# A change to a kernel

A Trainium2 kernel in raw Bass. Each change is traced through the code before it is run; then its result is given, and at the end why.

## The inputs

The reference program's inputs, by name, type and shape:

~~~text
x: float32 [8, 128, 128]
ctx_1024: float32 [8, 128, 128]
L0_xattn_wqg: float32 [128]
L0_xattn_bqg: float32 [128]
L0_xattn_wkg: float32 [128]
L0_xattn_bkg: float32 [128]
L0_xattn_wvg: float32 [128]
L0_xattn_bvg: float32 [128]
L0_xattn_wql: float32 [128]
L0_xattn_bql: float32 [128]
L0_xattn_wkl: float32 [128]
L0_xattn_bkl: float32 [128]
L0_xattn_wvl: float32 [128]
L0_xattn_bvl: float32 [128]
L0_xattn_wp: float32 [128]
L0_xattn_bp: float32 [128]
L0_ffn_router_w: float32 [8, 128]
L0_ffn_w1_w: float32 [8, 512, 128]
L0_ffn_w1_b: float32 [8, 512]
L0_ffn_w2_w: float32 [8, 128, 512]
L0_ffn_w2_b: float32 [8, 128]
L0_ffn_wg_w: float32 [8, 512, 128]
L0_ffn_wg_b: float32 [8, 512]
~~~

## The kernel

This version passes the check below. Parts that the changes do not touch are left out, as marked.

~~~python
from contextlib import ExitStack
import concourse.bass as bass
from concourse import mybir
F32 = mybir.dt.float32
F32R = mybir.dt.float32r
BF16 = mybir.dt.bfloat16
F16 = mybir.dt.float16
I32 = mybir.dt.int32
ALU = mybir.AluOpType
ACT = mybir.ActivationFunctionType
AX = mybir.AxisListType.X
P = 128
B = 8
D = 128
H = 4
HD = D // H
E = 8
F = 512
FC = F // P
K = 2
W3 = 2 * F + FC * D
BW = 2 * F + D
SMALL = 8 * HD + 5 + E + E * BW // P
PAIRS = K * B * P
T = (PAIRS + E * (P - 1)) // P
SCALE = float(D) ** -0.5
EPS = 1e-5
XG = 4
GN = 2
GB = B // GN
PARTS = 3
def program(nc, x, ctxn, ctxT, small_pack, bp_row, wpack, out):
    with ExitStack() as st:
        def sb(name, shape, dt=F32):
            return st.enter_context(nc.sbuf_tensor(name, shape, dt))
        def sem(name):
            return st.enter_context(nc.semaphore(name))
        def dram(name, shape, dt=F32):
            return nc.dram_tensor(name, shape, dt, kind="Internal").ap()
# ... lines 40 to 45 left out
        before = sb("before", [P, P], BF16)
# ... lines 47 to 49 left out
        tile_no = sb("tile_no", [P, T])
        lane_no = sb("lane_no", [P, P], F16)
        src_id = sb("src_id", [P, K, B])
        pad_row = sb("pad_row", [P, T])
        rank_no = sb("rank_no", [P, E])
        row_no = sb("row_no", [P, 1], I32)
        pick = sb("pick", [P, E, P], BF16)
        minus_half = sb("minus_half", [P, B])
        xs = sb("xs", [P, B, D])
        CW = D + 1
        cc = sb("cc", [P, B * (CW + P)])
# ... lines 61 to 63 left out
        row = small[:, 0:8 * HD].rearrange("p (a g j) -> p a g j", a=4, g=2)
        col = small[:, 8 * HD:8 * HD + 5]
# ... lines 66 to 70 left out
        stats = sb("stats", [P, B, 6])
        mean = sb("mean", [P, B])
        half = sb("half", [P, B])
        var = sb("var", [P, B])
        rstd = sb("rstd", [P, B])
        wqk = sb("wqk", [D, 2, HD])
        wqb = sb("wqb", [D, 2, HD])
        bqk = sb("bqk", [D, 2, HD])
        bqb = sb("bqb", [D, 2, HD])
        csum = sb("csum", [D, B, HD])
        gsel = sb("gsel", [D, B, HD])
        xsum = sb("xsum", [D, B])
        nmr = sb("nmr", [P, B])
        uq = sb("uq", [D, GN, 2, GB, HD])
        t2 = sb("t2", [D, GN, 2, GB, HD])
        s = sb("s", [D, GN, 2, GB, HD])
        smax = sb("smax", [D, GN, 2 * GB])
        rsum = sb("rsum", [D, GN, 2 * GB])
        mv = sb("mv", [D, GN, 2, GB, HD])
        mr = sb("mr", [D, GN, 2, GB, HD])
        mrT = sb("mrT", [D, GN, 2, GB, HD])
        blk = sb("blk", [D, GN, 2, GB, D])
# ... lines 93 to 106 left out
        slot_i = sb("slot_i", [P, K * B], I32)
        tile_i = sb("tile_i", [P, K * B], I32)
        lane_i = sb("lane_i", [P, K * B], I32)
# ... lines 110 to 117 left out
        in_tile = sb("in_tile", [P, K * B, T])
        tile_rhs = sb("tile_rhs", [P, K * B, 2, T], F16)
        lane_lhs = sb("lane_lhs", [P, K * B, P], F16)
# ... lines 121 to 123 left out
        src_i = sb("src_i", [P, T], I32)
# ... lines 125 to 141 left out
        ps = st.enter_context(nc.psum_tensor("ps", [P, 8, 512], F32))
        G = [ps[:, 2 * g:2 * g + 2, 0:2 * CW].rearrange("p k (b d) -> p k b d", d=CW) for g in range(GN)]
        CSUM = ps[:, 4:6, :].rearrange("p k (b d) -> p (k b) d", d=D)
        ATT = [ps[:, 6 + g, :].rearrange("p (b d) -> p b d", d=D) for g in range(GN)]
        XN2T = [ps[:, g, :].rearrange("p (b d) -> p b d", d=D) for g in range(GN)]
        LOGIT = [ps[:, 2 + g, 0:GB * E].rearrange("p (b e) -> p b e", e=E) for g in range(GN)]
        PLACE = ps[:, 4, 0:(B + 1) * E].rearrange("p (b e) -> p b e", e=E)
        INV = ps[:, 5, 0:2 * T].rearrange("p (c t) -> p c t", t=T)
# ... lines 150 to 162 left out
        consts = sem("consts"); ones_col = sem("ones_col"); blk_zero = sem("blk_zero"); pick_done = sem("pick_done")
        factors = sem("factors"); csum_ps = sem("csum_ps"); csum_sb = sem("csum_sb")
        uq_done = sem("uq_done")
        var_done = sem("var_done"); rstd_done = sem("rstd_done"); nmr_done = sem("nmr_done")
        xn_dve = sem("xn_dve"); xn_act = sem("xn_act")
        g_ps = sem("g_ps"); g_act = sem("g_act"); xsum_sb = sem("xsum_sb"); t2_done = sem("t2_done")
        s_done = sem("s_done"); exp_done = sem("exp_done"); attn_done = sem("attn_done")
        r_done = sem("r_done"); mrT_done = sem("mrT_done"); blk_act = sem("blk_act"); blk_dve = sem("blk_dve")
        att_ps = sem("att_ps"); xn2_dve = sem("xn2_dve"); xn2_act = sem("xn2_act"); tokens_out = sem("tokens_out")
        x1_done = sem("x1_done")
        xn2T_ps = sem("xn2T_ps"); xn2T_sb = sem("xn2T_sb"); logit_ps = sem("logit_ps")
        logit_sb = sem("logit_sb"); pexp_done = sem("pexp_done")
        chosen_done = sem("chosen_done"); place_ps = sem("place_ps"); experts_done = sem("experts_done")
        lane_done = sem("lane_done"); in_tile_done = sem("in_tile_done"); tile_rhs_act = sem("tile_rhs_act"); tile_rhs_done = sem("tile_rhs_done")
        lane_dve = sem("lane_dve"); lane_pool = sem("lane_pool")
        inv_ps = sem("inv_ps"); src_done = sem("src_done"); dst_done = sem("dst_done")
        gathered = [sem(f"gathered{i}") for i in range(XG)]
        scattered = [sem("scattered0"), sem("scattered1")]
        xT_ps = sem("xT_ps"); xT_hi_done = sem("xT_hi_done"); xT_lo_done = sem("xT_lo_done")
        gate_ps = sem("gate_ps"); up_ps = sem("up_ps"); act_done = sem("act_done"); hid_done = sem("hid_done")
        hT_ps = sem("hT_ps"); hT_hi_done = sem("hT_hi_done"); hT_lo_done = sem("hT_lo_done")
        y_ps = sem("y_ps"); y_done = sem("y_done")
        res_in = [sem(f"res_in{i}") for i in range(4)]
        fin_done = sem("fin_done"); out_done = sem("out_done")
        N_CONST = 10
        LANES_POOL = 3
        DVE_LOWS = (1, 3, 5, 7)
        def chunks(a):
            return a.rearrange("p (c d) -> p c d", d=D)
        def low_gate_up(eng, e):
            eng.wait_ge(w_hi_done, e + 1)
            return eng.tensor_tensor(w_lo[:, e, :], w_lo[:, e, :].bitcast(F32), w_hi[:, e, :].bitcast(F32), ALU.subtract)
        def low_down(eng, e):
            eng.wait_ge(w_hi_done, e + 1)
            return eng.tensor_tensor(w_down[:, e, :, 1, :], w_down[:, e, :, 1, :].bitcast(F32),
                                     w_down[:, e, :, 0, :].bitcast(F32), ALU.subtract)
        UNROLL = XG
        HEAD = 4
        TAIL = HEAD + (T - 1 - HEAD) // UNROLL * UNROLL
        def real(t):
            return not isinstance(t, int) or 0 <= t < T
        def again(t):
            return not isinstance(t, int) or t >= 2
        def pipeline(eng, turn):
            for s in range(-2, HEAD):
                turn(s, s % UNROLL, s % 2)
            with eng.Fori(HEAD, TAIL, UNROLL) as s:
                for i in range(UNROLL):
                    turn(s + i, i, i % 2)
            for s in range(TAIL, T + 2):
                turn(s, s % UNROLL, s % 2)
        block = st.enter_context(nc.Block())
        @block.sync
        def _(sp):
# ... lines 217 to 229 left out
            for g in range(GN):
                sp.wait_ge(xn2_dve, GB // 2 * (g + 1))
                sp.wait_ge(xn2_act, GB // 2 * (g + 1))
                gs = slice(g * GB, (g + 1) * GB)
                sp.dma_start(tokens[:, gs, :], xn2[:, gs, :]).then_inc(tokens_out, 16)
            sp.wait_ge(scattered[0], 16 * ((T + 1) // 2))
            sp.wait_ge(scattered[1], 16 * (T // 2))
# ... lines 237 to 244 left out
        def _(pool):
            done = [0]
            def step(ins):
                done[0] += 1
                ins.then_inc(pool_step, 1)
                pool.wait_ge(pool_step, done[0])
            def count(ap, pattern, base=0, per_row=0):
                pool.iota(ap, pattern, base=base, channel_multiplier=per_row,
                          allow_small_or_imprecise_dtypes=True).then_inc(consts, 1)
            pool.memset(ones[:], 1.0).then_inc(ones_col, 1)
            pool.memset(cn[:, :, D:CW], 1.0).then_inc(ones_col, 1)
            pool.memset(minus_half[:], -0.5)
            pool.memset(lower_p[:], float(P))
            pool.memset(before[:], 1.0)
            step(pool.memset(lower[:], 1.0))
            pool.affine_select(out=before[:], in_=before[:], compare_op=ALU.is_gt, fill=0.0, base=0,
                               pattern=[[1, P]], channel_multiplier=-1).then_inc(consts, 1)
            for a in (lower, lower_p):
                pool.affine_select(out=a[:], in_=a[:], compare_op=ALU.is_gt, fill=0.0, base=0,
                                   pattern=[[1, E], [-1, E]], channel_multiplier=0).then_inc(consts, 1)
            pool.iota(row_no[:], [[0, 1]], base=0, channel_multiplier=1).then_inc(ones_col, 1)
            pool.memset(ones_bf[:], 1.0).then_inc(ones_col, 1)
            count(tile_edge[:], [[P, T]])
            count(tile_no[:], [[1, T]])
# ... lines 269 to 271 left out
            pool.affine_select(out=ident[:], in_=ident[:], compare_op=ALU.not_equal, fill=1.0, base=0,
                               pattern=[[-1, P]], channel_multiplier=1).then_inc(consts, 1)
            count(pad_row[:], [[P, T]], base=PAIRS + 1, per_row=1)
            count(rank_no[:], [[-1, E]], base=E)
            def low(e):
                low_gate_up(pool, e)
                low_down(pool, e).then_inc(w_lo_pool, 1)
            def inverse_root(n):
                g = n % GN
                pool.wait_ge(var_done, n + 1)
                gs = slice(g * GB, (g + 1) * GB)
                pool.tensor_tensor(rstd[:, gs], var[:, gs], minus_half[:, gs], ALU.pow).then_inc(rstd_done, 1)
            inverse_root(0)
            inverse_root(1)
            pool.wait_ge(factors, 2)
            pool.wait_ge(csum_sb, 4)
            for g in range(GN):
                cs = csum[:, g * GB:(g + 1) * GB].unsqueeze(1).to_broadcast([D, 2, GB, HD])
                step(pool.tensor_tensor(uq[:, g], cs, bqk[:].unsqueeze(2).to_broadcast([D, 2, GB, HD]), ALU.mult))
                pool.tensor_tensor(uq[:, g], uq[:, g], bqb[:].unsqueeze(2).to_broadcast([D, 2, GB, HD]),
                                   ALU.add).then_inc(uq_done, 1)
            for g in range(GN):
                pool.wait_ge(xsum_sb, g + 1)
                gs = slice(g * GB, (g + 1) * GB)
                pool.tensor_tensor(t2[:, g], xsum[:, gs].unsqueeze(1).unsqueeze(3).to_broadcast([D, 2, GB, HD]),
                                   wqb[:].unsqueeze(2).to_broadcast([D, 2, GB, HD]), ALU.mult).then_inc(t2_done, 1)
            for g in range(GN):
                pool.wait_ge(attn_done, g + 1)
                step(pool.tensor_tensor(t2[:, g], s[:, g], row[:, 3].unsqueeze(2).to_broadcast([D, 2, GB, HD]), ALU.mult))
                pool.tensor_tensor(mr[:, g, 1], t2[:, g, 0], t2[:, g, 1], ALU.add).then_inc(r_done, 1)
            low(0)
            low(2)
            inverse_root(2)
            inverse_root(3)
            low(4)
            low(6)
            pool.wait_ge(lane_done, 1)
            for m in range(K * B - LANES_POOL, K * B):
                pool.tensor_scalar(lane_lhs[:, m, :], lane_no[:], lane_i[:, m:m + 1], None, ALU.is_equal).then_inc(lane_pool, 1)
            def gather(t):
                if t >= XG:
                    pool.wait_ge(xT_ps, t + 1 - XG)
                pool.indirect_dma_start(xg[:, t % XG, :], None, tokens_dram,
                                        bass.IndirectOffsetOnAxis(ap=src_i[:, t:t + 1], axis=0)).then_inc(gathered[t % XG], 16)
            def scatter(t):
                pool.wait_ge(y_done, t + 1)
                pool.indirect_dma_start(results_dram, bass.IndirectOffsetOnAxis(ap=dst_i[:, t:t + 1], axis=0),
                                        y[:, t % 2, :], None).then_inc(scattered[t % 2], 16)
            pool.wait_ge(src_done, 1)
            pool.wait_ge(tokens_out, 32)
            for t in range(XG):
# ... lines 323 to 331 left out
        def _(sc):
            sc.dma_start(xs[:, GB:B, :], x[GB:B].rearrange("b n d -> n b d")).then_inc(x_in[1], 16)
            sc.dma_start(small[:], small_pack).then_inc(small_in, 16)
            sc.dma_start(bp[:], bp_row).then_inc(bp_in, 16)
            def high(e):
                sc.wait_ge(w_in[e], 32)
                sc.copy(w_hi[:, e, :], w_lo[:, e, :].bitcast(F32))
                sc.copy(w_down[:, e, :, 0, :], w_down[:, e, :, 1, :].bitcast(F32)).then_inc(w_hi_done, 1)
            def normed(src, dst, g, n, dst_done):
                sc.wait_ge(nmr_done, n + 1)
                for b in range(g * GB + 1, (g + 1) * GB, 2):
                    sc.activation(dst[:, b, :], src[:, b, :], ACT.Identity, bias=nmr[:, b:b + 1],
                                  scale=rstd[:, b:b + 1]).then_inc(dst_done, 1)
            for g in range(GN):
                normed(xs, xn, g, g, xn_act)
            sc.wait_ge(csum_ps, 2)
            for h in range(H):
                hs = slice(h * HD, (h + 1) * HD)
                sc.copy(csum[hs], CSUM[hs, :, hs]).then_inc(csum_sb, 1)
            high(0)
            for g in range(GN):
                sc.wait_ge(xsum_sb, g + 1)
                for h in (2, 3):
                    hs = slice(h * HD, (h + 1) * HD)
                    sc.copy(gsel[hs, g * GB:(g + 1) * GB].rearrange("p (k b) j -> p k b j", k=2),
                            G[g][hs, :, :, hs]).then_inc(g_act, 1)
            high(1)
            for g in range(GN):
                sc.wait_ge(s_done, g + 1)
                sc.activation(s[:, g], s[:, g], ACT.Exp, scale=SCALE).then_inc(exp_done, 1)
            high(2)
            for g in range(GN):
                sc.wait_ge(mrT_done, g + 1)
                sc.wait_ge(blk_zero, 1)
                for h in (2, 3):
                    hs = slice(h * HD, (h + 1) * HD)
                    sc.copy(blk[hs, g, :, :, hs].rearrange("p m b d -> p (m b) d"),
                            mrT[hs, g].rearrange("p m b d -> p (m b) d")).then_inc(blk_act, 1)
            for e in range(3, E):
                high(e)
            for g in range(GN):
                gs = slice(g * GB, (g + 1) * GB)
                normed(x1, xn2, g, GN + g, xn2_act)
                sc.wait_ge(xn2T_ps, GB * (g + 1))
                sc.copy(xn2T[:, gs, :], XN2T[g]).then_inc(xn2T_sb, 1)
            for g in range(GN):
                gs = slice(g * GB, (g + 1) * GB)
                sc.wait_ge(logit_sb, g + 1)
                sc.activation(prob[:, gs], logit[:, gs], ACT.Exp).then_inc(pexp_done, 1)
            sc.activation(act[:, 0, 0:1], minus_half[:, 0:1], ACT.Gelu)
            sc.wait_ge(in_tile_done, 1)
            for k in range(K):
                sc.mul(tile_rhs[:, k * B:(k + 1) * B, 1, :], in_tile[:, k * B:(k + 1) * B], k + 1.0).then_inc(tile_rhs_act, 1)
            def turn(s, i, q):
                if real(s):
# ... lines 387 to 407 left out
        def _(v):
            done = [0]
            def mark(ins):
                done[0] += 1
                ins.then_inc(dve_step, 1)
                return done[0]
            def after(n):
                v.wait_ge(dve_step, n)
            def step(ins):
                after(mark(ins))
            def both(op):
                for g in range(GN):
                    if last[g]:
                        after(last[g])
                    last[g] = mark(op(g))
            last = [0] * GN
            def part(a, g):
                return a[:, g * GB:(g + 1) * GB]
            def stats_of(src, g):
                for b in range(g * GB, (g + 1) * GB):
                    last[g] = mark(v.bn_stats(stats[:, b, :], src[:, b, :]))
            def variance(gs, n):
                st = [stats[:, g * GB:(g + 1) * GB, :] for g in range(GN)]
                for g in gs:
                    after(last[g])
                    mark(v.tensor_tensor(part(half, g), st[g][:, :, 1], st[g][:, :, 4], ALU.subtract))
                    mark(v.tensor_tensor(part(mean, g), st[g][:, :, 1], st[g][:, :, 4], ALU.add))
                    last[g] = mark(v.tensor_tensor(part(var, g), st[g][:, :, 2], st[g][:, :, 5], ALU.add))
                for g in gs:
                    after(last[g])
                    last[g] = mark(v.scalar_tensor_tensor(out=part(half, g), in0=part(half, g), scalar=D / 4.0,
                                                          in1=part(half, g), op0=ALU.mult, op1=ALU.mult))
                for g in gs:
                    after(last[g])
                    last[g] = mark(v.tensor_tensor(part(var, g), part(var, g), part(half, g), ALU.add))
                for g in gs:
                    after(last[g])
                    v.tensor_scalar(part(var, g), part(var, g), 1.0 / D, EPS, ALU.mult, ALU.add).then_inc(var_done, 1)
                    last[g] = mark(v.tensor_scalar(part(mean, g), part(mean, g), 0.5, None, ALU.mult))
            def normed(src, dst, g, n, dst_done):
                v.wait_ge(rstd_done, n + 1)
                after(last[g])
                v.scalar_tensor_tensor(out=part(nmr, g), in0=part(mean, g), scalar=-1.0, in1=part(rstd, g),
                                       op0=ALU.mult, op1=ALU.mult).then_inc(nmr_done, 1)
                for b in range(g * GB, (g + 1) * GB, 2):
                    v.tensor_scalar(dst[:, b, :], src[:, b, :], mean[:, b:b + 1], rstd[:, b:b + 1],
                                    ALU.subtract, ALU.mult).then_inc(dst_done, 1)
            def low(e):
                low_gate_up(v, e)
                low_down(v, e).then_inc(w_lo_dve, 1)
            v.memset(b_rows[:].bitcast(I32), 0).then_inc(brow_zero, 1)
            v.memset(blk[:].rearrange("p g m b d -> p (g m b d)"), 0.0).then_inc(blk_zero, 1)
# ... lines 460 to 464 left out
            variance((0, 1), 0)
            def factor(dst_, a, c, f):
                for m in range(2):
                    ins = v.tensor_scalar(dst_[:, m, :], row[:, a, m, :], col[:, c + m:c + m + 1], f, ALU.mult, ALU.mult)
                ins.then_inc(factors, 1)
            v.wait_ge(small_in, 16)
            factor(bqk, 0, 2, 1.0)
            factor(bqb, 1, 2, float(P))
            for g in range(GN):
                normed(xs, xn, g, g, xn_dve)
            factor(wqk, 0, 0, 1.0)
            factor(wqb, 1, 0, 1.0)
            step(v.tensor_copy(b_part[:, 0], b_raw[:]))
            step(v.tensor_tensor(b_rest[:, 0], b_raw[:], b_part[:, 0], ALU.subtract))
            step(v.tensor_copy(b_part[:, 1], b_rest[:, 0]))
            step(v.tensor_tensor(b_rest[:, 1], b_rest[:, 0], b_part[:, 1], ALU.subtract))
            v.tensor_copy(b_part[:, 2], b_rest[:, 1]).then_inc(b_split, 1)
            def by_head(a):
                return a.unsqueeze(2).to_broadcast([D, 2, GB, HD])
            def flat(a, g):
                return a[:, g].rearrange("p m b j -> p (m b) j")
            def over(a, g):
                return a[:, g].unsqueeze(2).to_broadcast([D, 2 * GB, HD])
            for g in range(GN):
                v.wait_ge(g_ps, GB * (g + 1))
                v.tensor_copy(part(xsum, g).rearrange("p (k b) -> p k b", k=2), G[g][:, :, :, D]).then_inc(xsum_sb, 1)
                for h in (0, 1):
                    hs = slice(h * HD, (h + 1) * HD)
                    last[g] = mark(v.tensor_copy(gsel[hs, g * GB:(g + 1) * GB].rearrange("p (k b) j -> p k b j", k=2),
                                                 G[g][hs, :, :, hs]))
            def scores(g):
                v.wait_ge(g_act, 2 * (g + 1))
                return v.tensor_tensor(s[:, g], part(gsel, g).unsqueeze(1).to_broadcast([D, 2, GB, HD]), by_head(wqk[:]), ALU.mult)
            v.wait_ge(factors, 4)
            both(scores)
            def ctx_part(g):
                v.wait_ge(uq_done, g + 1)
                return v.tensor_tensor(s[:, g], s[:, g], uq[:, g], ALU.add)
            both(ctx_part)
            def sum_part(g):
                v.wait_ge(t2_done, g + 1)
                return v.tensor_tensor(s[:, g], s[:, g], t2[:, g], ALU.add)
            both(sum_part)
            both(lambda g: v.tensor_reduce(smax[:, g], flat(s, g), AX, ALU.max))
            for g in range(GN):
                after(last[g])
                v.tensor_tensor(flat(s, g), flat(s, g), over(smax, g), ALU.subtract).then_inc(s_done, 1)
            low(DVE_LOWS[0])
            def total(g):
                v.wait_ge(exp_done, g + 1)
                return v.tensor_reduce(rsum[:, g], flat(s, g), AX, ALU.add)
            both(total)
            both(lambda g: v.reciprocal(rsum[:, g], rsum[:, g]))
            both(lambda g: v.tensor_scalar(rsum[:, g], rsum[:, g], col[:, 4:5], 2.0, ALU.mult, ALU.mult))
            for g in range(GN):
                after(last[g])
                v.tensor_tensor(flat(s, g), flat(s, g), over(rsum, g), ALU.mult).then_inc(attn_done, 1)
            for g in range(GN):
                v.wait_ge(attn_done, g + 1)
                last[g] = mark(v.tensor_tensor(mv[:, g], s[:, g], by_head(row[:, 2]), ALU.mult))
            both(lambda g: v.tensor_tensor(mr[:, g, 0], mv[:, g, 0], mv[:, g, 1], ALU.add))
            for g in range(GN):
                v.wait_ge(r_done, g + 1)
                after(last[g])
                v.transpose(mrT[:, g].rearrange("p m b j -> p (m b j)"),
                            mr[:, g].rearrange("p m b j -> p (m b j)")).then_inc(mrT_done, 1)
            v.wait_ge(blk_zero, 1)
            for g in range(GN):
                v.wait_ge(mrT_done, g + 1)
                for h in (0, 1):
                    hs = slice(h * HD, (h + 1) * HD)
                    v.tensor_copy(blk[hs, g, :, :, hs].rearrange("p m b d -> p (m b) d"),
                                  mrT[hs, g].rearrange("p m b d -> p (m b) d")).then_inc(blk_dve, 1)
            v.wait_ge(ones_col, 4)
            step(v.tensor_scalar(row_no[:], row_no[:], E - 1, None, ALU.bitwise_and))
            v.wait_ge(consts, 7)
            v.tensor_scalar(pick[:], tile_no[:, 0:E].unsqueeze(2).to_broadcast([P, E, P]), row_no[:, 0:1], None,
                            ALU.is_equal).then_inc(pick_done, 1)
            for g in range(GN):
                v.wait_ge(att_ps, g + 1)
                v.tensor_tensor(part(x1, g), part(xs, g), ATT[g], ALU.add).then_inc(x1_done, 1)
                v.wait_ge(x1_done, g + 1)
                stats_of(x1, g)
                variance((g,), GN)
            for g in range(GN):
                normed(x1, xn2, g, GN + g, xn2_dve)
            low(DVE_LOWS[1])
            low(DVE_LOWS[2])
            v.wait_ge(consts, N_CONST)
            for g in range(GN):
                v.wait_ge(logit_ps, g + 1)
                last[g] = mark(v.tensor_reduce(part(lmax, g), LOGIT[g], AX, ALU.max))
            for g in range(GN):
                after(last[g])
                v.tensor_tensor(part(logit, g), LOGIT[g], part(lmax, g).unsqueeze(2).to_broadcast([P, GB, E]),
                                ALU.subtract).then_inc(logit_sb, 1)
            ranks = rank_no[:].unsqueeze(1).to_broadcast([P, GB, E])
            def wide(a, g):
                return part(a, g).unsqueeze(2).to_broadcast([P, GB, E])
# ... lines 564 to 576 left out
            for g in range(GN):
                after(last[g])
                v.tensor_tensor(part(chosen, g), part(mask[:, 0], g), part(mask[:, 1], g), ALU.add).then_inc(chosen_done, 1)
            for g in range(GN):
                v.wait_ge(pexp_done, g + 1)
                last[g] = mark(v.tensor_reduce(part(psum_e, g), part(prob, g), AX, ALU.add))
            v.wait_ge(place_ps, 1)
            step(v.tensor_tensor(cmp[:], PLACE[:, B, :].unsqueeze(2).to_broadcast([P, E, B]),
                                 tile_edge[:, 0:B].unsqueeze(1).to_broadcast([P, E, B]), ALU.is_gt))
            step(v.tensor_reduce(ntile[:], cmp[:], AX, ALU.add))
            step(v.tensor_tensor(cmp[:], lower_p[:], ntile[:].unsqueeze(1).to_broadcast([P, E, E]), ALU.mult))
            step(v.tensor_reduce(first[:], cmp[:], AX, ALU.add))
            step(v.tensor_tensor(place[:], PLACE[:, 0:B, :], first[:].unsqueeze(1).to_broadcast([P, B, E]), ALU.add))
            step(v.tensor_tensor(prod[:], mask[:], place[:].unsqueeze(1).to_broadcast([P, K, B, E]), ALU.mult))
            with nc.allow_low_precision(reason="whole numbers under 2^24"):
                step(v.tensor_reduce(slot_i[:].rearrange("p (k b) -> p k b", k=K), prod[:], AX, ALU.add))
            v.tensor_scalar(lane_i[:], slot_i[:], P - 1, None, ALU.bitwise_and).then_inc(lane_done, 1)
            step(v.tensor_scalar(tile_i[:], slot_i[:], 7, None, ALU.logical_shift_right))
            v.tensor_tensor(in_tile[:], tile_i[:].unsqueeze(2).to_broadcast([P, K * B, T]),
                            tile_no[:].unsqueeze(1).to_broadcast([P, K * B, T]), ALU.is_equal).then_inc(in_tile_done, 1)
            v.wait_ge(in_tile_done, 1)
            v.tensor_tensor(tile_rhs[:, :, 0, :], in_tile[:],
                            src_id[:].rearrange("p k b -> p (k b)").unsqueeze(2).to_broadcast([P, K * B, T]),
                            ALU.mult).then_inc(tile_rhs_done, 1)
            v.wait_ge(lane_done, 1)
            for m in range(K * B - LANES_POOL):
                v.tensor_scalar(lane_lhs[:, m, :], lane_no[:], lane_i[:, m:m + 1], None, ALU.is_equal).then_inc(lane_dve, 1)
            step(v.scalar_tensor_tensor(out=past[:], in0=ntile[:], scalar=float(P), in1=first[:], op0=ALU.mult, op1=ALU.add))
            step(v.tensor_tensor(cmp_t[:], tile_edge[:].unsqueeze(2).to_broadcast([P, T, E]),
                                 past[:].unsqueeze(1).to_broadcast([P, T, E]), ALU.is_ge))
            step(v.tensor_reduce(expert[:], cmp_t[:], AX, ALU.add))
            v.tensor_scalar(expert_i[:, 0:T], expert[:], E - 1.0, None, ALU.min).then_inc(experts_done, 1)
            v.wait_ge(inv_ps, 1)
            v.tensor_copy(src_i[:], INV[:, 0, :]).then_inc(src_done, 1)
            step(v.tensor_copy(dst[:], INV[:, 1, :]))
            mark(v.scalar_tensor_tensor(out=pad[:], in0=dst[:], scalar=0.0, in1=pad_row[:], op0=ALU.is_equal, op1=ALU.mult))
            step(v.scalar_tensor_tensor(out=dst[:], in0=INV[:, 0, :], scalar=2.0, in1=dst[:], op0=ALU.mult, op1=ALU.add))
            step(v.tensor_tensor(dst[:], dst[:], pad[:], ALU.add))
            v.tensor_scalar(dst_i[:], dst[:], 1.0, None, ALU.subtract).then_inc(dst_done, 1)
            low(DVE_LOWS[3])
            step(v.reciprocal(psum_e[:], psum_e[:]))
            step(v.tensor_tensor(prob[:], prob[:], psum_e[:].unsqueeze(2).to_broadcast([P, B, E]), ALU.mult))
            step(v.tensor_tensor(gated[:], mask[:], prob[:].unsqueeze(1).to_broadcast([P, K, B, E]), ALU.mult))
            gates = mark(v.tensor_reduce(gate[:], gated[:], AX, ALU.add))
            def turn(s, i, q):
                if real(s):
                    v.wait_ge(up_ps, s + 1)
                    v.wait_ge(act_done, s + 1)
                    if again(s):
                        v.wait_ge(hT_ps, s - 1)
                    v.tensor_tensor(hid[:, q, :], pU[q], act[:, q, :], ALU.mult).then_inc(hid_done, 1)
                if real(s - 1):
                    v.wait_ge(hT_hi_done, s)
# ... lines 630 to 638 left out
                if real(s - 2):
                    v.wait_ge(y_ps, s - 1)
                    if again(s - 2):
                        v.wait_ge(scattered[q], (s - 2 - q) * 8)
                    v.tensor_reduce(y[:, q, :], pY.rearrange("p (c d) -> p d c", c=2), AX, ALU.add).then_inc(y_done, 1)
            pipeline(v, turn)
            after(gates)
# ... lines 646 to 656 left out
        def _(pe):
            def warm(n, bank):
                for _ in range(n):
                    pe.matmul(ps[:, bank, :], ones_bf[:], ones_bf[:].unsqueeze(1).to_broadcast([P, 4, P]), start=True, stop=True)
            pe.wait_ge(ones_col, 4)
            warm(8, 6)
            pe.wait_ge(ones_col, 4)
            pe.wait_ge(c_in, 16)
            for i in range(2):
# ... lines 666 to 675 left out
            pe.wait_ge(s_done, 1)
            warm(16, 4)
            for g in range(GN):
                pe.wait_ge(blk_dve, 2 * (g + 1))
                pe.wait_ge(blk_act, 2 * (g + 1))
                pe.matmul(ps[:, 6 + g, :], ones[:], blk[:, g, 1].rearrange("p b d -> p (b d)"), start=False, stop=False)
                for b in range(GB):
                    mm = pe.matmul(ATT[g][:, b, :], cT[:, g * GB + b, :], blk[:, g, 0, b, :], start=False, stop=(b == GB - 1))
                mm.then_inc(att_ps, 1)
            warm(8, 4)
            pe.wait_ge(consts, N_CONST)
            for g in range(GN):
                for b in range(g * GB, (g + 1) * GB):
                    pe.wait_ge((xn2_dve, xn2_act)[b % 2], b // 2 + 1)
                    pe.transpose(XN2T[g][:, b % GB, :], xn2[:, b, :], ident[:]).then_inc(xn2T_ps, 1)
            for g in range(GN):
                pe.wait_ge(xn2T_sb, g + 1)
                for b in range(GB):
                    mm = pe.matmul(LOGIT[g][:, b, :], xn2T[:, g * GB + b, :], rw[:], start=True, stop=True)
                mm.then_inc(logit_ps, 1)
            pe.wait_ge(chosen_done, GN)
            pe.matmul(PLACE, before[:], chosen[:], start=True, stop=False)
            for b in range(B):
                mm = pe.matmul(PLACE[:, b + 1:B + 1, :], ones_bf[:],
                               chosen[:, b, :].unsqueeze(1).to_broadcast([P, B - b, E]), start=False, stop=(b == B - 1))
            mm.then_inc(place_ps, 1)
            pe.wait_ge(x1_done, GN)
            warm(10, 7)
            pe.wait_ge(tile_rhs_done, 1)
            pe.wait_ge(tile_rhs_act, K)
            order = list(range(K * B - LANES_POOL)) + list(range(K * B - LANES_POOL, K * B))
            for m in order:
                if m < K * B - LANES_POOL:
                    pe.wait_ge(lane_dve, m + 1)
                else:
                    pe.wait_ge(lane_pool, m + 1 - (K * B - LANES_POOL))
                mm = pe.matmul(INV, lane_lhs[:, m, :], tile_rhs[:, m], start=(m == order[0]), stop=(m == order[-1]))
            mm.then_inc(inv_ps, 1)
            warm(12, 7)
            pe.wait_ge(experts_done, 1)
            pe.wait_ge(brow_in, 16)
            pe.wait_ge(pick_done, 1)
            pe.wait_ge(w_lo_pool, E - len(DVE_LOWS))
            pe.wait_ge(w_lo_dve, len(DVE_LOWS))
            def expert_of(t):
                return nc.values_load(expert_i[0:1, bass.ds(t, 1)], engines=(mybir.EngineType.PE,), min_val=0, max_val=E - 1,
                                      skip_runtime_bounds_check_because="a count of at most E, cut to E - 1")
            def turn(s, i, q):
                e_down = expert_of(s - 2) if real(s - 2) else None
                if real(s - 1):
# ... lines 726 to 728 left out
                    for c in range(FC):
                        mm = pe.transpose(pH[1 - q][:, c, :], hid[:, 1 - q, c * P:(c + 1) * P], ident[:])
                    mm.then_inc(hT_ps, 1)
                if real(s - 2):
                    e = e_down
# ... lines 734 to 739 left out
                    for c in range(FC):
                        pe.matmul(pY[:, 0:D], hT_lo[:, q, c, :], w_down[:, e, c, 0, :], start=False, stop=False)
                    pe.matmul(pY[:, 0:D], pick[:, e, :], b_rows[:, 2 * F:BW], start=False, stop=True).then_inc(y_ps, 1)
                if real(s + 2):
                    x = (i + 2) % XG
# ... lines 745 to 759 left out
def kernel(**inputs):
# ... lines 761 to 778 left out
    args = [nc.dram_tensor(k, v.shape, F32, kind="ExternalInput").ap() for k, v in arrays.items()]
    out = nc.dram_tensor("out", (B, P, D), F32, kind="ExternalOutput").ap()
# ... lines 781 to 784 left out
~~~

## The check

Each version is built for the chip and then run in the instruction-level simulator with its race detector on. The run must end, and the outputs must be finite and agree with the reference within bounds. A version can fail by a data race, a semaphore race, a deadlock, NaN or inf, wrong values, a read of memory that it has not written, or a refusal by the build. The simulator fills memory that was never written with NaN and refuses most reads of bytes that still belong to an earlier tile.

## Change 1, to the kernel above

~~~diff
--- before.py
+++ after.py
@@ -74,9 +74,9 @@
         var = sb("var", [P, B])
         rstd = sb("rstd", [P, B])
         wqk = sb("wqk", [D, 2, HD])
-        wqb = sb("wqb", [D, 2, HD])
         bqk = sb("bqk", [D, 2, HD])
-        bqb = sb("bqb", [D, 2, HD])
+        bq_sum = sb("bq_sum", [D, 2])
+        qsum = sb("qsum", [D, 2, B])
         csum = sb("csum", [D, B, HD])
         gsel = sb("gsel", [D, B, HD])
         xsum = sb("xsum", [D, B])
@@ -173,8 +173,7 @@
         xn2T_ps = sem("xn2T_ps"); xn2T_sb = sem("xn2T_sb"); logit_ps = sem("logit_ps")
         logit_sb = sem("logit_sb"); pexp_done = sem("pexp_done")
         chosen_done = sem("chosen_done"); place_ps = sem("place_ps"); experts_done = sem("experts_done")
-        lane_done = sem("lane_done"); in_tile_done = sem("in_tile_done"); tile_rhs_act = sem("tile_rhs_act"); tile_rhs_done = sem("tile_rhs_done")
-        lane_dve = sem("lane_dve"); lane_pool = sem("lane_pool")
+        lane_done = sem("lane_done"); tile_done = sem("tile_done"); in_tile_done = sem("in_tile_done"); tile_rhs_act = sem("tile_rhs_act"); tile_rhs_done = sem("tile_rhs_done")
         inv_ps = sem("inv_ps"); src_done = sem("src_done"); dst_done = sem("dst_done")
         gathered = [sem(f"gathered{i}") for i in range(XG)]
         scattered = [sem("scattered0"), sem("scattered1")]
@@ -185,8 +184,7 @@
         res_in = [sem(f"res_in{i}") for i in range(4)]
         fin_done = sem("fin_done"); out_done = sem("out_done")
         N_CONST = 10
-        LANES_POOL = 3
-        DVE_LOWS = (1, 3, 5, 7)
+        DVE_LOWS = (6, 7)
         def chunks(a):
             return a.rearrange("p (c d) -> p c d", d=D)
         def low_gate_up(eng, e):
@@ -283,31 +281,34 @@
                 pool.tensor_tensor(rstd[:, gs], var[:, gs], minus_half[:, gs], ALU.pow).then_inc(rstd_done, 1)
             inverse_root(0)
             inverse_root(1)
-            pool.wait_ge(factors, 2)
+            pool.wait_ge(factors, 1)
             pool.wait_ge(csum_sb, 4)
             for g in range(GN):
                 cs = csum[:, g * GB:(g + 1) * GB].unsqueeze(1).to_broadcast([D, 2, GB, HD])
-                step(pool.tensor_tensor(uq[:, g], cs, bqk[:].unsqueeze(2).to_broadcast([D, 2, GB, HD]), ALU.mult))
-                pool.tensor_tensor(uq[:, g], uq[:, g], bqb[:].unsqueeze(2).to_broadcast([D, 2, GB, HD]),
-                                   ALU.add).then_inc(uq_done, 1)
-            for g in range(GN):
-                pool.wait_ge(xsum_sb, g + 1)
-                gs = slice(g * GB, (g + 1) * GB)
-                pool.tensor_tensor(t2[:, g], xsum[:, gs].unsqueeze(1).unsqueeze(3).to_broadcast([D, 2, GB, HD]),
-                                   wqb[:].unsqueeze(2).to_broadcast([D, 2, GB, HD]), ALU.mult).then_inc(t2_done, 1)
+                pool.tensor_tensor(uq[:, g], cs, bqk[:].unsqueeze(2).to_broadcast([D, 2, GB, HD]),
+                                   ALU.mult).then_inc(uq_done, 1)
+            low(0)
+            low_gate_up(pool, 1)
             for g in range(GN):
                 pool.wait_ge(attn_done, g + 1)
-                step(pool.tensor_tensor(t2[:, g], s[:, g], row[:, 3].unsqueeze(2).to_broadcast([D, 2, GB, HD]), ALU.mult))
-                pool.tensor_tensor(mr[:, g, 1], t2[:, g, 0], t2[:, g, 1], ALU.add).then_inc(r_done, 1)
-            low(0)
-            low(2)
+                pool.tensor_tensor(t2[:, g], s[:, g], row[:, 3].unsqueeze(2).to_broadcast([D, 2, GB, HD]),
+                                   ALU.mult).then_inc(r_done, 1)
+            low_down(pool, 1).then_inc(w_lo_pool, 1)
+            low_down(pool, 2)
             inverse_root(2)
+            low_down(pool, 3)
             inverse_root(3)
+            low_gate_up(pool, 2).then_inc(w_lo_pool, 1)
+            low_gate_up(pool, 3).then_inc(w_lo_pool, 1)
             low(4)
-            low(6)
-            pool.wait_ge(lane_done, 1)
-            for m in range(K * B - LANES_POOL, K * B):
-                pool.tensor_scalar(lane_lhs[:, m, :], lane_no[:], lane_i[:, m:m + 1], None, ALU.is_equal).then_inc(lane_pool, 1)
+            low(5)
+            pool.wait_ge(tile_done, 1)
+            pool.tensor_tensor(in_tile[:], tile_i[:].unsqueeze(2).to_broadcast([P, K * B, T]),
+                               tile_no[:].unsqueeze(1).to_broadcast([P, K * B, T]), ALU.is_equal).then_inc(in_tile_done, 1)
+            pool.wait_ge(in_tile_done, 1)
+            pool.tensor_tensor(tile_rhs[:, :, 0, :], in_tile[:],
+                               src_id[:].rearrange("p k b -> p (k b)").unsqueeze(2).to_broadcast([P, K * B, T]),
+                               ALU.mult).then_inc(tile_rhs_done, 1)
             def gather(t):
                 if t >= XG:
                     pool.wait_ge(xT_ps, t + 1 - XG)
@@ -348,18 +349,19 @@
             for h in range(H):
                 hs = slice(h * HD, (h + 1) * HD)
                 sc.copy(csum[hs], CSUM[hs, :, hs]).then_inc(csum_sb, 1)
-            high(0)
             for g in range(GN):
                 sc.wait_ge(xsum_sb, g + 1)
                 for h in (2, 3):
                     hs = slice(h * HD, (h + 1) * HD)
                     sc.copy(gsel[hs, g * GB:(g + 1) * GB].rearrange("p (k b) j -> p k b j", k=2),
                             G[g][hs, :, :, hs]).then_inc(g_act, 1)
+            high(0)
             high(1)
             for g in range(GN):
                 sc.wait_ge(s_done, g + 1)
                 sc.activation(s[:, g], s[:, g], ACT.Exp, scale=SCALE).then_inc(exp_done, 1)
             high(2)
+            high(3)
             for g in range(GN):
                 sc.wait_ge(mrT_done, g + 1)
                 sc.wait_ge(blk_zero, 1)
@@ -367,7 +369,7 @@
                     hs = slice(h * HD, (h + 1) * HD)
                     sc.copy(blk[hs, g, :, :, hs].rearrange("p m b d -> p (m b) d"),
                             mrT[hs, g].rearrange("p m b d -> p (m b) d")).then_inc(blk_act, 1)
-            for e in range(3, E):
+            for e in range(4, E):
                 high(e)
             for g in range(GN):
                 gs = slice(g * GB, (g + 1) * GB)
@@ -469,11 +471,10 @@
                 ins.then_inc(factors, 1)
             v.wait_ge(small_in, 16)
             factor(bqk, 0, 2, 1.0)
-            factor(bqb, 1, 2, float(P))
+            v.tensor_scalar(bq_sum[:], col[:, 2:4], float(P), None, ALU.mult).then_inc(factors, 1)
             for g in range(GN):
                 normed(xs, xn, g, g, xn_dve)
             factor(wqk, 0, 0, 1.0)
-            factor(wqb, 1, 0, 1.0)
             step(v.tensor_copy(b_part[:, 0], b_raw[:]))
             step(v.tensor_tensor(b_rest[:, 0], b_raw[:], b_part[:, 0], ALU.subtract))
             step(v.tensor_copy(b_part[:, 1], b_rest[:, 0]))
@@ -492,24 +493,37 @@
                     hs = slice(h * HD, (h + 1) * HD)
                     last[g] = mark(v.tensor_copy(gsel[hs, g * GB:(g + 1) * GB].rearrange("p (k b) j -> p k b j", k=2),
                                                  G[g][hs, :, :, hs]))
+            v.wait_ge(factors, 3)
+            for m in range(2):
+                for g in range(GN):
+                    v.wait_ge(xsum_sb, g + 1)
+                    k = mark(v.tensor_scalar(part(qsum[:, m], g), part(xsum, g), col[:, m:m + 1], bq_sum[:, m:m + 1],
+                                             ALU.mult, ALU.add))
             def scores(g):
                 v.wait_ge(g_act, 2 * (g + 1))
                 return v.tensor_tensor(s[:, g], part(gsel, g).unsqueeze(1).to_broadcast([D, 2, GB, HD]), by_head(wqk[:]), ALU.mult)
-            v.wait_ge(factors, 4)
             both(scores)
+            after(k)
+            for g in range(GN):
+                v.tensor_tensor(t2[:, g], qsum[:, :, g * GB:(g + 1) * GB].unsqueeze(3).to_broadcast([D, 2, GB, HD]),
+                                by_head(row[:, 1]), ALU.mult).then_inc(t2_done, 1)
             def ctx_part(g):
                 v.wait_ge(uq_done, g + 1)
                 return v.tensor_tensor(s[:, g], s[:, g], uq[:, g], ALU.add)
-            both(ctx_part)
             def sum_part(g):
                 v.wait_ge(t2_done, g + 1)
                 return v.tensor_tensor(s[:, g], s[:, g], t2[:, g], ALU.add)
             both(sum_part)
+            both(ctx_part)
             both(lambda g: v.tensor_reduce(smax[:, g], flat(s, g), AX, ALU.max))
             for g in range(GN):
                 after(last[g])
                 v.tensor_tensor(flat(s, g), flat(s, g), over(smax, g), ALU.subtract).then_inc(s_done, 1)
-            low(DVE_LOWS[0])
+            v.wait_ge(ones_col, 4)
+            step(v.tensor_scalar(row_no[:], row_no[:], E - 1, None, ALU.bitwise_and))
+            v.wait_ge(consts, 7)
+            v.tensor_scalar(pick[:], tile_no[:, 0:E].unsqueeze(2).to_broadcast([P, E, P]), row_no[:, 0:1], None,
+                            ALU.is_equal).then_inc(pick_done, 1)
             def total(g):
                 v.wait_ge(exp_done, g + 1)
                 return v.tensor_reduce(rsum[:, g], flat(s, g), AX, ALU.add)
@@ -525,6 +539,7 @@
             both(lambda g: v.tensor_tensor(mr[:, g, 0], mv[:, g, 0], mv[:, g, 1], ALU.add))
             for g in range(GN):
                 v.wait_ge(r_done, g + 1)
+                last[g] = mark(v.tensor_tensor(mr[:, g, 1], t2[:, g, 0], t2[:, g, 1], ALU.add))
                 after(last[g])
                 v.transpose(mrT[:, g].rearrange("p m b j -> p (m b j)"),
                             mr[:, g].rearrange("p m b j -> p (m b j)")).then_inc(mrT_done, 1)
@@ -535,11 +550,6 @@
                     hs = slice(h * HD, (h + 1) * HD)
                     v.tensor_copy(blk[hs, g, :, :, hs].rearrange("p m b d -> p (m b) d"),
                                   mrT[hs, g].rearrange("p m b d -> p (m b) d")).then_inc(blk_dve, 1)
-            v.wait_ge(ones_col, 4)
-            step(v.tensor_scalar(row_no[:], row_no[:], E - 1, None, ALU.bitwise_and))
-            v.wait_ge(consts, 7)
-            v.tensor_scalar(pick[:], tile_no[:, 0:E].unsqueeze(2).to_broadcast([P, E, P]), row_no[:, 0:1], None,
-                            ALU.is_equal).then_inc(pick_done, 1)
             for g in range(GN):
                 v.wait_ge(att_ps, g + 1)
                 v.tensor_tensor(part(x1, g), part(xs, g), ATT[g], ALU.add).then_inc(x1_done, 1)
@@ -548,8 +558,8 @@
                 variance((g,), GN)
             for g in range(GN):
                 normed(x1, xn2, g, GN + g, xn2_dve)
-            low(DVE_LOWS[1])
-            low(DVE_LOWS[2])
+            for e in DVE_LOWS:
+                low(e)
             v.wait_ge(consts, N_CONST)
             for g in range(GN):
                 v.wait_ge(logit_ps, g + 1)
@@ -590,30 +600,23 @@
             step(v.tensor_tensor(prod[:], mask[:], place[:].unsqueeze(1).to_broadcast([P, K, B, E]), ALU.mult))
             with nc.allow_low_precision(reason="whole numbers under 2^24"):
                 step(v.tensor_reduce(slot_i[:].rearrange("p (k b) -> p k b", k=K), prod[:], AX, ALU.add))
-            v.tensor_scalar(lane_i[:], slot_i[:], P - 1, None, ALU.bitwise_and).then_inc(lane_done, 1)
-            step(v.tensor_scalar(tile_i[:], slot_i[:], 7, None, ALU.logical_shift_right))
-            v.tensor_tensor(in_tile[:], tile_i[:].unsqueeze(2).to_broadcast([P, K * B, T]),
-                            tile_no[:].unsqueeze(1).to_broadcast([P, K * B, T]), ALU.is_equal).then_inc(in_tile_done, 1)
-            v.wait_ge(in_tile_done, 1)
-            v.tensor_tensor(tile_rhs[:, :, 0, :], in_tile[:],
-                            src_id[:].rearrange("p k b -> p (k b)").unsqueeze(2).to_broadcast([P, K * B, T]),
-                            ALU.mult).then_inc(tile_rhs_done, 1)
-            v.wait_ge(lane_done, 1)
-            for m in range(K * B - LANES_POOL):
-                v.tensor_scalar(lane_lhs[:, m, :], lane_no[:], lane_i[:, m:m + 1], None, ALU.is_equal).then_inc(lane_dve, 1)
+            v.tensor_scalar(tile_i[:], slot_i[:], 7, None, ALU.logical_shift_right).then_inc(tile_done, 1)
+            step(v.tensor_scalar(lane_i[:], slot_i[:], P - 1, None, ALU.bitwise_and))
+            v.wait_ge(consts, N_CONST)
+            for m in range(K * B):
+                v.tensor_scalar(lane_lhs[:, m, :], lane_no[:], lane_i[:, m:m + 1], None, ALU.is_equal).then_inc(lane_done, 1)
+            v.wait_ge(inv_ps, 1)
+            v.tensor_copy(src_i[:], INV[:, 0, :]).then_inc(src_done, 1)
             step(v.scalar_tensor_tensor(out=past[:], in0=ntile[:], scalar=float(P), in1=first[:], op0=ALU.mult, op1=ALU.add))
             step(v.tensor_tensor(cmp_t[:], tile_edge[:].unsqueeze(2).to_broadcast([P, T, E]),
                                  past[:].unsqueeze(1).to_broadcast([P, T, E]), ALU.is_ge))
             step(v.tensor_reduce(expert[:], cmp_t[:], AX, ALU.add))
             v.tensor_scalar(expert_i[:, 0:T], expert[:], E - 1.0, None, ALU.min).then_inc(experts_done, 1)
-            v.wait_ge(inv_ps, 1)
-            v.tensor_copy(src_i[:], INV[:, 0, :]).then_inc(src_done, 1)
             step(v.tensor_copy(dst[:], INV[:, 1, :]))
             mark(v.scalar_tensor_tensor(out=pad[:], in0=dst[:], scalar=0.0, in1=pad_row[:], op0=ALU.is_equal, op1=ALU.mult))
             step(v.scalar_tensor_tensor(out=dst[:], in0=INV[:, 0, :], scalar=2.0, in1=dst[:], op0=ALU.mult, op1=ALU.add))
             step(v.tensor_tensor(dst[:], dst[:], pad[:], ALU.add))
             v.tensor_scalar(dst_i[:], dst[:], 1.0, None, ALU.subtract).then_inc(dst_done, 1)
-            low(DVE_LOWS[3])
             step(v.reciprocal(psum_e[:], psum_e[:]))
             step(v.tensor_tensor(prob[:], prob[:], psum_e[:].unsqueeze(2).to_broadcast([P, B, E]), ALU.mult))
             step(v.tensor_tensor(gated[:], mask[:], prob[:].unsqueeze(1).to_broadcast([P, K, B, E]), ALU.mult))
@@ -682,7 +685,7 @@
                 for b in range(GB):
                     mm = pe.matmul(ATT[g][:, b, :], cT[:, g * GB + b, :], blk[:, g, 0, b, :], start=False, stop=(b == GB - 1))
                 mm.then_inc(att_ps, 1)
-            warm(8, 4)
+            warm(11, 4)
             pe.wait_ge(consts, N_CONST)
             for g in range(GN):
                 for b in range(g * GB, (g + 1) * GB):
@@ -703,13 +706,9 @@
             warm(10, 7)
             pe.wait_ge(tile_rhs_done, 1)
             pe.wait_ge(tile_rhs_act, K)
-            order = list(range(K * B - LANES_POOL)) + list(range(K * B - LANES_POOL, K * B))
-            for m in order:
-                if m < K * B - LANES_POOL:
-                    pe.wait_ge(lane_dve, m + 1)
-                else:
-                    pe.wait_ge(lane_pool, m + 1 - (K * B - LANES_POOL))
-                mm = pe.matmul(INV, lane_lhs[:, m, :], tile_rhs[:, m], start=(m == order[0]), stop=(m == order[-1]))
+            for m in range(K * B):
+                pe.wait_ge(lane_done, m + 1)
+                mm = pe.matmul(INV, lane_lhs[:, m, :], tile_rhs[:, m], start=(m == 0), stop=(m == K * B - 1))
             mm.then_inc(inv_ps, 1)
             warm(12, 7)
             pe.wait_ge(experts_done, 1)
~~~

### Trace

1. Hunks in order.
   - Buffers: `wqb` and `bqb` go; `bq_sum [D,2]` and `qsum [D,2,B]` come.
   - Semaphores: `lane_dve` and `lane_pool` go, `tile_done` comes.
   - Constants: `LANES_POOL` goes; `DVE_LOWS` becomes `(6, 7)`.
   - GpSimd: `factors` wait falls to 1; `uq` is one multiply; the `t2` product leaves; `r_done` moves to the `t2` multiply; lows are reordered and split; `in_tile` and `tile_rhs[:, :, 0]` arrive.
   - ScalarE: `high(0)` follows the `gsel` copies; `high(3)` precedes the `blk` copies.
   - VectorE: `bq_sum`, `qsum`, `t2` and `mr[:, g, 1]` arrive; `sum_part` precedes `ctx_part`; `pick` moves up; lows 6 and 7 stand together; all 16 lanes are here; the `src_i` copy precedes the expert count.
   - TensorE: `warm(11, 4)`; one loop waits on `lane_done`.

2. Is the algebra kept? The old sum was csum·bqk + P·row1·col[2+m], plus xsum·row1·col[m]. The new `qsum` is xsum·`col[:, m:m+1]` + `bq_sum[:, m:m+1]`, with `bq_sum` = P·`col[:, 2:4]`, and `t2` = `qsum`·`row[:, 1]`. The product expands to the same two terms. `row[:, 1]` is [P,2,HD], and `by_head` makes it [D,2,GB,HD]; `qsum[:, :, 0:4].unsqueeze(3)` is [D,2,4,1]. Shapes match, and only rounding differs.

3. `factors` counts: the bqk factor gives 1, `bq_sum` 2, wqk 3. GpSimd needs only `bqk`, and `pool.wait_ge(factors, 1)` is met by the second bqk instruction, which follows the first on one in-order engine. VectorE waits for 3 before reading `bq_sum`. No wait for 4 is left in print. The two pointer scalars are both F32, meeting the shared-dtype rule that the Trainium skill states under DVE scalar operands.

4. `qsum` to `t2`: does VectorE read its own output too early? Four marked operations run, (m,g) = (0,0), (0,1), (1,0), (1,1); `k` keeps the last mark. `after(k)` stands before the `t2` multiply. `xsum` is covered by `v.wait_ge(xsum_sb, g + 1)`. The `t2` operations increment `t2_done`, and `sum_part` waits for g+1. Then `both(ctx_part)` waits `last[g]` from `sum_part` and `uq_done`. `both` advances `s` with a wait at every stage, so the read-after-write hazard that the Trainium skill describes for the Vector engine is covered.

5. Reuse of `t2` by GpSimd: it overwrites `t2[:, g]` after `attn_done >= g+1`. VectorE's `sum_part` read of `t2` was waited on through `last[g]` before later steps that lead to `attn_done`, so the write is ordered. VectorE then waits `r_done >= g+1`, writes `mr[:, g, 1]` with a mark, and `after(last[g])` precedes the transpose. That higher mark also covers the earlier `mr[:, g, 0]` mark. Ordered both ways.

6. Low-half counts on GpSimd: `low(0)` gives 1, `low_down(1)` 2, `low_gate_up(2)` 3, `low_gate_up(3)` 4, `low(4)` 5, `low(5)` 6. TensorE waits `E - len(DVE_LOWS)` = 6, and `w_lo_dve` 2 for experts 6 and 7. Are the unsignalled `low_down(2)` and `low_down(3)` covered? Each core processes its share of instructions in turn, and the signalling ones come later on the same queue with the same partitions, so an all-core completion of the later one implies the earlier. `low_gate_up(1)` likewise precedes `low_down(1)`. All eight experts appear once in each half.

7. Does the new order deadlock? GpSimd stops at `low(0)` for `w_hi_done` 1 and at `low_gate_up(1)` for 2, before the `attn_done` wait. ScalarE issues `high(0)` and `high(1)` before its exponentials, and neither waits on that GpSimd work. `uq_done` is already given. Next `low_down(2)` and `low_down(3)` need 3 and 4: `high(2)` and `high(3)` come before the `mrT_done` wait. `r_done` for both groups precedes these lows, so mrT, blk, att, x1 and `var_done` 3 and 4 proceed. VectorE reaches lows 6 and 7 after `normed`, which needs `rstd_done` 4 from `inverse_root(3)`, and ScalarE's `high(4..7)` waits only on `w_in`. The weight DMA issue lines are left out; printed lines form no cycle.

8. Moved `pick`: `row_no` is covered by `ones_col` 4 (ones, cn, row_no, ones_bf), and the step orders the in-place AND. `tile_no` is the fifth `consts` increment (before, lower, lower_p, tile_edge, tile_no), below the wait for 7. The waits moved with it.

9. GpSimd `in_tile`: `tile_i` is VectorE's, signalled by `tile_done`. `tile_no` and `src_id` are constants from before. Does GpSimd ever wait for its own iota? The removed `step` on `uq` was one such wait. The chain through `uq_done`, `s_done`, `exp_done` and `attn_done` returns to GpSimd and proves the later `uq` operation complete on every core; VectorE's `consts >= 7` before the `total` chain covers `tile_no` too. The iota of `src_id` is not printed; it is presumably in the constants block. `in_tile` then reaches the multiply through `pool.wait_ge(in_tile_done, 1)`.

10. Is that operand set legal? All sit in SBUF, so the GpSimd ban on PSUM is kept. `is_equal` on this engine with an I32 scalar and F16 output already ran as `tensor_scalar`; here it is `tensor_tensor` with I32 and F32 inputs. The Trainium skill does not say that this mixture is refused; some risk stays.

11. Lanes: `lane_i` is stepped before use, and that step also follows `tile_i`. `lane_done` climbs 1 to 16; TensorE waits m+1 for m = 0, 7, 15, that is 1, 8, 16. `start` is at m = 0 and `stop` at 15. ScalarE writes `tile_rhs` half 1 after `in_tile_done`, disjoint from half 0; TensorE waits for both.

12. `inv_ps` now precedes `experts_done` on VectorE; on TensorE the INV matmuls also precede `pe.wait_ge(experts_done, 1)`, so there is no cycle. `src_done` comes before the remaining INV reads, as it did; bank 7 warmups do not touch bank 5. Which banks the later pipeline uses is partly left out (`turn`). `experts_done` still precedes the `dst` reads, and the `dst` reads still follow `src_done`, so the order among them is not loosened.

13. `warm(11, 4)` adds three matmuls in bank 4, before PLACE's `start=True` and after CSUM was read (`csum_sb` feeds `s_done`, awaited before `warm(16, 4)`). Space shrinks: 512 bytes go, 72 come per partition.

14. Weighing: no printed line leaves an access unordered, a count short or a cycle. The riskiest new access is GpSimd's `in_tile` multiply chain, closed by `pool.wait_ge(tile_done, 1)` and `pool.wait_ge(in_tile_done, 1)`; the residue is the mixed-dtype compare and unseen lines. The forecast is a pass.

Verdict before the run: it passes the check (chance of passing: 82 in 100).

### Result

The version was refused by the build.

~~~text
AssertionError: tensor_tensor on nc.gpsimd: is_equal with in0 dt.int32, in1 dt.float32 and out dt.float32 has no Pool-engine datapath: with a floating-point out the Pool engine runs only pow, or add, subtract and mult on floating-point inputs (neuron-cc: NCC_IBIR766 "the Pool engine only supports pow/add/subtract/mult for float TensorTensor", or NCC_IXCG966 / NCC_IXCG083 when in0 is a 32- or 64-bit integer); use nc.vector.tensor_tensor
  line 780, in kernel: program(nc, *args, out)
  line 242, in program: @block.gpsimd
  line 306, in _: pool.tensor_tensor(in_tile[:], tile_i[:].unsqueeze(2).to_broadcast([P, K * B, T]),
~~~

## Trying a fix

The message refuses the compare that fills `in_tile`: `ALU.is_equal` over I32 `tile_i` and F32 `tile_no`, written to F32 `in_tile`. With a floating-point output the Pool engine's `tensor_tensor` runs only pow, or add, subtract and mult on floating-point inputs. Change 1 set this off by moving the compare from `v` to `pool`. Step 10 argued from the old lane compare, but that was `tensor_scalar`, another instruction. Casting `tile_i` would not help, since the operation itself is barred. The compare needs VectorE, where the passing kernel ran it, with a wait on `tile_done` between writing and reading `tile_i`. The following multiply can stay on GpSimd: mult, F32 inputs, F16 output. The other printed Pool `tensor_tensor` calls use mult, subtract or pow, so none repeats the slip.

~~~diff
--- before.py
+++ after.py
@@ -303,7 +303,4 @@
             low(4)
             low(5)
-            pool.wait_ge(tile_done, 1)
-            pool.tensor_tensor(in_tile[:], tile_i[:].unsqueeze(2).to_broadcast([P, K * B, T]),
-                               tile_no[:].unsqueeze(1).to_broadcast([P, K * B, T]), ALU.is_equal).then_inc(in_tile_done, 1)
             pool.wait_ge(in_tile_done, 1)
             pool.tensor_tensor(tile_rhs[:, :, 0, :], in_tile[:],
@@ -602,4 +599,7 @@
                 step(v.tensor_reduce(slot_i[:].rearrange("p (k b) -> p k b", k=K), prod[:], AX, ALU.add))
             v.tensor_scalar(tile_i[:], slot_i[:], 7, None, ALU.logical_shift_right).then_inc(tile_done, 1)
+            v.wait_ge(tile_done, 1)
+            v.tensor_tensor(in_tile[:], tile_i[:].unsqueeze(2).to_broadcast([P, K * B, T]),
+                            tile_no[:].unsqueeze(1).to_broadcast([P, K * B, T]), ALU.is_equal).then_inc(in_tile_done, 1)
             step(v.tensor_scalar(lane_i[:], slot_i[:], P - 1, None, ALU.bitwise_and))
             v.wait_ge(consts, N_CONST)
~~~

The refused form is gone, and VectorE accepted this compare before. `tile_done` orders the read of `tile_i`; `in_tile_done` still rises once and releases both ScalarE and GpSimd. VectorE's earlier wait for `N_CONST` likely also orders GpSimd's read of `src_id` behind its iota. No count or space changes. The build stopped at this line, so a fault in the later blocks or a race may still be hidden; a pass is likelier. Chance of passing: 85 in 100.

The patched version passed the check.

The run confirms that the build accepts the compare on VectorE and that the simulator finds no fault; the patched version was not run on a chip. The patch cures the fault and gives up part of the change: the compare's move to GpSimd. The multiply into `tile_rhs` stays there. That the compare "needs VectorE" holds only for the two-tensor form: the kernel before the change ran `is_equal` on GpSimd as `tensor_scalar`, and that form was not tried for `in_tile`. That `N_CONST` also covers `src_id` was a guess at left-out lines, marked "likely". No printed line shows another place to mend.

## Why change 1 failed

The deciding rule comes from the message: a floating-point output limits GpSimd's two-tensor form to a short list of operations, and a comparison is not on it. The assertion is raised while the GpSimd block is built, before any scheduling or data matters. Before the change the same operands went through `v.tensor_tensor`, where this limit does not apply.

On a chip. The build refuses this version, so no program exists and nothing reaches a chip.

The trace in hindsight. Step 10 reached the right instruction and closed it too lightly, with "some risk stays". An absence of evidence against the mixture was taken as leave to pass. The step also never wrote down that the output `in_tile` is F32.

The printed code held a warning. Every printed `tensor_tensor` on GpSimd in the passing kernel uses `subtract`, `mult`, `add` or `pow`, and the printed declarations give the dtypes of the moved comparison. With the rule known, those lines decide the case.

Step 14 then called the multiply chain the riskiest access and closed it by its waits on `tile_done` and `in_tile_done`. The legality of the compare, which was the open question, was left as a residue under a forecast of a pass. The counts in steps 3, 6, 11 and 13 hold on recount.

To carry over. When a `tensor_tensor` moves from VectorE to GpSimd, set its ALU operation and all three dtypes against what GpSimd accepts: with a floating-point output, only `pow`, or `add`, `subtract` and `mult` on floating-point inputs. A comparison accepted there as `tensor_scalar` is no evidence for the two-tensor form.
